# A change to a kernel

A Trainium2 kernel in raw Bass. Each change is traced through the code before it is run; then its result is given, and at the end why.

## The inputs

From the reference program:

~~~python
kernel_name = 'mk_prb_d2_jaxref_r8_f9c1cd'
~~~

The reference program's inputs, by name, type and shape:

~~~text
L0_attn_x: float32 [32, 256, 128]
L0_attn_Wq: float32 [128, 128]
L0_attn_bq: float32 [128]
L0_attn_Wdown: float32 [128, 32]
L0_attn_bdown: float32 [32]
L0_attn_Wup: float32 [32, 256]
L0_attn_bup: float32 [256]
L0_attn_Wout: float32 [128, 128]
L0_attn_bout: float32 [128]
L0_ffn_W_gate: float32 [128, 8]
L0_ffn_W_in: float32 [8, 128, 512]
L0_ffn_b_in: float32 [8, 512]
L0_ffn_W_out: float32 [8, 512, 128]
L0_ffn_b_out: float32 [8, 128]
L1_attn_W_in: float32 [128, 384]
L1_attn_b_in: float32 [384]
L1_attn_k0: float32 [1, 128, 128]
L1_attn_k1: float32 [1, 128, 128]
L1_attn_gamma: float32 [128]
L1_attn_beta: float32 [128]
L1_attn_W_out: float32 [128, 128]
L1_attn_b_out: float32 [128]
L1_ffn_gate_w: float32 [8, 128]
L1_ffn_w1: float32 [8, 128, 512]
L1_ffn_b1: float32 [8, 512]
L1_ffn_w2: float32 [8, 512, 128]
L1_ffn_b2: float32 [8, 128]
~~~

## The kernel

This version passes the check below. Parts that the changes do not touch are left out, as marked.

~~~python
import concourse.bass as bass
from concourse import mybir
from contextlib import ExitStack
P = 128
BATCH, TIME, D = 32, 256, 128
BLKS = TIME // P
NT = BATCH * BLKS
H, DH = 16, 8
LAT = 32
E, HID = 8, 512
MK = HID // P
FT = 256
FR = FT // P
NF = 2 * NT * P // FT + E - 1
NFL = NF
DR = D + 1
FILL = 8
NFILL = -(-NF * FT // (FILL * P))
TOKS = NT * P
TAPS = 128
SCALE = float(DH) ** -0.5
EPS = 1e-5
BIG = 3.0e38
# ... lines 24 to 26 left out
C_END = C_M2 + 1
NTHR = NT * P // FT
# ... lines 29 to 31 left out
WCAT = HID + MK * D + MK
NPAIR = NT // 2
NG = NT // 4
OWN = 15
PVS = OWN - 2
T_FIRST = 14
PER_STEP = 4
def tiles_of(b):
    f0 = PER_STEP * (b - T_FIRST)
    return [f for f in range(max(f0, 0), min(f0 + PER_STEP, NF))]
LAST_STEP = max(NPAIR + 2, T_FIRST + (NF - 1) // PER_STEP)
def mixed_layers(nc, x, consts, w128, w32, rows, moe0, bout0, moe1, bout1, kpad0, kpad1, out):
    fp32, bf16, i32, u32 = mybir.dt.float32, mybir.dt.bfloat16, mybir.dt.int32, mybir.dt.uint32
    ALU, ACT, AX = mybir.AluOpType, mybir.ActivationFunctionType, mybir.AxisListType
    ds = bass.ds
    ctx = ExitStack()
    with ctx:
        def sb(name, shape, dt=fp32):
            return ctx.enter_context(nc.sbuf_tensor(name, shape, dt))
        def sem(name):
            return ctx.enter_context(nc.semaphore(name))
        def dram(name, shape, dt=fp32):
            return nc.dram_tensor(name, shape, dt, kind="Internal").ap()
# ... lines 55 to 59 left out
        X = sb("X", [P, NT, D])
        XN = sb("XN", [P, NT, DR])
        BG = sb("BG", [P, 16384])
        FF = sb("FF", [P, 8736])
        TPB = sb("TPB", [P, 4104])
# ... lines 65 to 94 left out
        iota = cst[:, C_IOTA:C_IOTA + NFL]
        prod = BG[:, 0:8192].rearrange("p (s n) -> p s n", s=2)
        prodv = BG[:, 8192:12288]
        xp = BG[:, 12288:13312].rearrange("p (s n) -> p s n", s=4)
        S = BG[:, 13312:14336].rearrange("p (s n) -> p s n", s=2)
        Mx = BG[:, 14336:14368]
        Sm = BG[:, 14368:14400]
        Rc = BG[:, 14400:14432]
        O = BG[:, 14432:14688]
        On = BG[:, 14688:15456].rearrange("p (s n) -> p s n", s=3)
        OT = BG[:, 15456:15712]
        Y0 = BG[:, 0:8192].rearrange("p (s c n) -> p s c n", s=4, c=8)
        boutf = BG[0:3, 8192:10240].rearrange("p (l n) -> p l n", l=2)
        bout3 = BG[0:3, 10240:11264].bitcast(bf16).rearrange("p (l n) -> p l n", l=2)
        part = BG[0:3, 11264:12288]
        parts = BG[0:3, 4096:5120]
        partb = BG[0:3, 5120:5632].bitcast(bf16)
        V = BG[:, 0:8192]
        X1 = BG[:, 8192:16384]
        R = X1.rearrange("p (j d) -> p j d", d=D)
        X2 = X[:, :, :].rearrange("p j d -> p (j d)")
        Vj = V.rearrange("p (d j) -> p j d", j=NT)
        VX1j = BG[:, :].rearrange("p (d j) -> p j d", j=NT)
        X2j = X2.rearrange("p (d j) -> p j d", j=NT)
        Y1 = X2.rearrange("p (s c n) -> p s c n", s=4, c=8)
        Yr = [Y0, Y1]
        wc = FF[:, 0:4112].rearrange("p (s n) -> p s n", s=4)
        xs = FF[:, 4112:4112 + 4 * FR * DR].rearrange("p (s r n) -> p s r n", s=4, r=FR)
        xsT = FF[:, 5152:5664].rearrange("p (s n) -> p s n", s=2)
        hT = FF[:, 5664:7712].rearrange("p (s m n) -> p s m n", s=2, m=MK)
        ys = FF[:, 7712:8736].rearrange("p (s n) -> p s n", s=4)
        xTr = FF[:, 6688:7712].rearrange("p (s n) -> p s n", s=2)
        rt = [FF[:, i * 512:(i + 1) * 512].rearrange("p (j e) -> p j e", e=E) for i in range(9)]
        rcmp = FF[:, 5120:5120 + NFL * E]
        rws = TPB[0:1, 0:R_END]
        brow = TPB[0:3, 1024:1024 + B_END]
        qkv = TPB[:, 0:3072].rearrange("p (s t n) -> p s t n", s=4, t=2)
        pat = TPB[:, 3072:3072 + FILL * DR]
        patr = pat.rearrange("p (r d) -> p r d", r=FILL)
        tp = [a.rearrange("p (c n) -> p c n", c=8) for a in (TPB[:, 0:2048], TPB[:, 2048:4096], FF[:, 5664:7712])]
        ps = [ctx.enter_context(nc.psum_tensor(f"ps{i}", [P, 512], fp32)) for i in range(8)]
        psH = ps[0:4]
        psT, psY, psQ, psA = ps[4:8]
        psC = [psQ, psA]
        psO, psS = psH[2:4]
        s_x = [sem(f"x_loaded{i}") for i in range(4)]
        s_cst = sem("weights_loaded")
        s_w3 = sem("kv_weights_loaded")
        s_set = sem("setup_done")
        s_wps = sem("fused_weights_psum")
        s_bps = sem("bias_psum")
        s_brow = sem("bias_rows_ready")
        s_b3 = sem("bias_parts_ready")
        s_pst = sem("pool_part_step")
        s_pat = sem("fill_pattern_ready")
        s_zf = [sem(f"sorted_x{n}_filled") for n in range(2)]
        s_v = sem("vector_step")
        s_bf = sem("bout_loaded")
        s_bo3 = sem("bout_split")
        s_bo3st = sem("bout_parts_stored")
        s_var = sem("variance_ready")
        s_rstd = sem("std_ready")
        s_xn = sem("xn_ready")
        s_tr = sem("xn_transposed")
        s_xt = sem("xT_ready")
        s_gate = sem("gate_logits")
        s_xtst = [sem(f"xT_stored{i}") for i in range(2)]
        s_ex = sem("gate_exp")
        s_rin = sem("route_exp_in")
        s_tot = sem("route_totals")
        s_rank = sem("route_counts_in")
        s_rows = sem("row_indices_ready")
        s_route = sem("routed")
        s_sc = sem("rows_scattered")
        s_w = [sem(f"expert_tile_loaded{i}") for i in range(4)]
        s_xs = [sem(f"rows_loaded{i}") for i in range(4)]
        s_XT = sem("rows_transposed")
        s_xsT = sem("xsT_ready")
        s_H = sem("hidden_psum")
        s_gelu = sem("hidden_ready")
        s_Y = sem("expert_out_psum")
        s_yev = sem("expert_out_ready")
        s_ysc = [sem(f"expert_out_scattered{i}") for i in range(4)]
        s_yl = [sem(f"token_outputs_loaded{i}") for i in range(4)]
        s_xp = [sem(f"xp_loaded{i}") for i in range(4)]
        s_qps = sem("qkv_psum")
        s_qkv = sem("qkv_ready")
        s_pp = sem("pool_product_halves")
        s_own = sem("vector_products_ready")
        s_S = sem("scores_psum")
        s_pvp = sem("value_products_ready")
        s_O = sem("heads_psum")
        s_sub = sem("scores_ready")
        s_exp = sem("probs_ready")
        s_pv = sem("values_weighted")
        s_on = sem("heads_ready")
        s_ot = sem("heads_transposed")
        s_otsb = sem("headsT_ready")
        s_ao = sem("attention_out_psum")
        s_xup = sem("attention_added")
        s_scaled = sem("expert_outputs_scaled")
        s_comb = sem("combined")
        s_resst = sem("x1_stored")
        s_resld = sem("x1_loaded")
        s_hg = sem("hn_ready")
        s_htr = sem("hn_transposed")
        s_hT = sem("hT_ready")
        s_pps = sem("projection_psum")
        s_pev = sem("projection_ready")
        s_tp = [sem(f"toeplitz_loaded{i}") for i in range(3)]
        s_cmm = sem("conv_psum")
        s_cev = sem("conv_ready")
        s_cg = sem("conv_gathered")
        s_ctr = sem("conv_transposed")
        s_cT = sem("convT_ready")
        s_ops = sem("conv_out_psum")
        s_oev = sem("conv_out_added")
        s_out = sem("out_stored")
        block = ctx.enter_context(nc.Block())
        x_v = x.rearrange("b (k p) d -> p k b d", p=P)
        out_v = out.rearrange("b (k p) d -> p k b d", p=P)
        sx_v = [t[0:NF * FT, :].rearrange("(f p r) d -> f p (r d)", p=P, r=FR) for t in sorted_x]
        fill_v = [t.rearrange("(c p r) d -> c p (r d)", p=P, r=FILL) for t in sorted_x]
        y_v = [t[0:2 * TOKS, :].rearrange("(p n) d -> p (n d)", p=P) for t in y_d]
        moe, bout_d, kpad = [moe0, moe1], [bout0, bout1], [kpad0, kpad1]
        YW = 8 * 2 * D
        def wait(eng, s, n):
            if n > 0:
                eng.wait_ge(s, n)
        def qk_product(eng, b, t, h0=0, n=H):
            q = qkv[:, b % 4, t, h0 * DH:(h0 + n) * DH].rearrange("p (h e) -> p h e", h=n)
            k = qkv[:, b % 4, t, D:2 * D].rearrange("p (g e) -> p g e", g=H)
            o = t * 2048 + h0 * D
            return eng.tensor_tensor(
                prod[:, b % 2, o:o + n * D].rearrange("p (h g e) -> p h g e", h=n, g=H),
                q[:, :, None, :].to_broadcast([P, n, H, DH]), k[:, None, :, :].to_broadcast([P, n, H, DH]), ALU.mult)
        @block.sync
        def _(sp):
            for c in range(4):
                k, b0 = c // 2, (c % 2) * 16
                sp.dma_start(X[:, c * 16:(c + 1) * 16, :], x_v[:, k, b0:b0 + 16, :]).then_inc(s_x[c], 16)
            xt_pairs = xt_d.rearrange("g p (h n) -> g h p n", h=2)
            def fill(layer, c):
                sp.dma_start(fill_v[layer][c, :, :], pat).then_inc(s_zf[layer], 16)
            def load_xp(m):
                wait(sp, s_qps, 2 * (m - 4) + 2)
                sp.dma_start(xp[:, m % 4, :], xt_pairs[m // 2, m % 2, :, :]).then_inc(s_xp[m % 4], 16)
            sp.wait_ge(s_pat, 1)
            for c in range(NFILL - NG):
                fill(0, c)
            for g in range(NG):
                sp.wait_ge(s_xt, g + 1)
                sp.dma_start(xt_d[g, :, :], xT[:, g % 2, :]).then_inc(s_xtst[g % 2], 16)
                fill(0, NFILL - NG + g)
                if g == 1:
                    for s in range(2):
                        sp.wait_ge(s_xtst[s], 16)
                    for m in range(4):
                        load_xp(m)
            for s in range(2):
                sp.wait_ge(s_xtst[s], 16 * (NG // 2))
            def load_rows(layer, f):
                G = layer * NF + f
                sp.dma_start(xs[:, G % 4, :, :].rearrange("p r n -> p (r n)"), sx_v[layer][f, :, :])\
                    .then_inc(s_xs[G % 4], 16)
            def load_weights(layer, f):
                G = layer * NF + f
                e = sp.value_load(eid[0:1, f:f + 1], min_val=0, max_val=E - 1)
                sp.dma_start(wc[:, G % 4, :], moe[layer][ds(e, 1), :, :].rearrange("a p n -> p (a n)"))\
                    .then_inc(s_w[G % 4], 16)
                sp.dma_start(bo[0:3, G % 4, :], bo3_d[layer][:, ds(e * D, D)]).then_inc(s_w[G % 4], 16)
            def first_tiles(layer):
                sp.wait_ge(s_route, layer + 1)
                for f in range(4):
                    load_weights(layer, f)
                sp.wait_ge(s_sc, 16 * 2 * NT * (layer + 1))
                for f in range(4):
                    load_rows(layer, f)
            def tile_ahead(layer, f):
                sp.wait_ge(s_yev, layer * NF + f - 3)
                load_rows(layer, f)
                load_weights(layer, f)
            def load_outputs(layer):
                for s in range(4):
                    last = max(G for G in range((layer + 1) * NF) if G % 4 == s)
                    sp.wait_ge(s_ysc[s], 32 * (last // 4 + 1))
                for i in range(8):
                    if layer == 0 and i == 0:
                        sp.wait_ge(s_sub, NPAIR)
                    if layer == 1 and i == 0:
                        sp.wait_ge(s_cev, 32)
                    wait(sp, s_comb, 8 * layer + i - 3 if i >= 4 else 0)
                    sp.dma_start(Yr[layer][:, i % 4, :, :].rearrange("p c n -> p (c n)"),
                                 y_v[layer][:, i * YW:(i + 1) * YW]).then_inc(s_yl[i % 4], 16)
# ... lines 289 to 304 left out
            def conv_matrices(cv):
                for n in range(D // 8):
                    N = 16 * cv + n
                    wait(sp, s_cmm, N - 2)
                    if N == 2:
                        sp.wait_ge(s_pps, NT)
                    src = bass.AP(kpad[cv].tensor, n * (8 * 3 * TAPS) + cv, [[1, P], [3 * TAPS, 8], [1, 2 * P]])
                    sp.dma_start(tp[N % 3], src).then_inc(s_tp[N % 3], 16)
# ... lines 313 to 333 left out
        def _(pool):
            psteps = [0]
            def plink(ins):
                psteps[0] += 1
                ins.then_inc(s_pst, 1)
                pool.wait_ge(s_pst, psteps[0])
            def in_three_parts(dst, src, n):
                m1 = cst[0:3, C_M1:C_M1 + 1].to_broadcast([3, n])
                m2 = cst[0:3, C_M2:C_M2 + 1].to_broadcast([3, n])
                plink(pool.tensor_copy(partb[:, 0:n], src))
                plink(pool.tensor_tensor(parts[:, 0:n], partb[:, 0:n], m1, ALU.mult))
                plink(pool.tensor_tensor(part[:, 0:n], parts[:, 0:n], src, ALU.add))
                plink(pool.tensor_copy(partb[:, 0:n], part[:, 0:n]))
                plink(pool.tensor_tensor(parts[:, 0:n], partb[:, 0:n], m2, ALU.mult))
                plink(pool.tensor_tensor(part[:, 0:n], parts[:, 0:n], part[:, 0:n], ALU.add))
                plink(pool.tensor_copy(dst, part[:, 0:n]))
            plink(pool.memset(pat, 0.0))
# ... lines 351 to 356 left out
            in_three_parts(b3[0:3, :], brow, B_END)
            pool.sem_inc(s_b3, 1)
            pool.wait_ge(s_bf, 32)
            for layer in range(2):
                in_three_parts(bout3[:, layer, :], boutf[:, layer, :], E * D)
            for layer in range(2):
                pool.dma_start(bo3_d[layer], bout3[:, layer, :]).then_inc(s_bo3st, 16)
            pool.sem_inc(s_bo3, 1)
            def scatter(layer):
                pool.wait_ge(s_rows, layer + 1)
                pool.wait_ge(s_zf[layer], 16 * NFILL)
                for k in range(2):
                    wait(pool, s_sc, 16 * NT * (2 * layer + k))
                    plink(pool.tensor_copy(XN[:, :, D].bitcast(u32), tags[:, k, :]))
                    for j in range(NT):
                        pool.indirect_dma_start(
                            sorted_x[layer], bass.IndirectOffsetOnAxis(ap=idx[:, k, j:j + 1], axis=0),
                            XN[:, j, :], None).then_inc(s_sc, 16)
            def scatter_outputs(layer, f):
                G = layer * NF + f
                pool.wait_ge(s_yev, G + 1)
                for r in range(FR):
                    pool.indirect_dma_start(
                        y_d[layer], bass.IndirectOffsetOnAxis(ap=yidx[:, G % 4, r:r + 1], axis=0),
                        ys[:, G % 4, r * D:(r + 1) * D], None).then_inc(s_ysc[G % 4], 16)
            scatter(0)
            for b in range(OWN - 1, LAST_STEP + 1):
                late = [f - 3 for f in tiles_of(b) if f >= 3]
                if b + 1 < NPAIR:
                    pool.wait_ge(s_qkv, 2 * (b + 1) + 2)
                    pool.wait_ge(s_pv, b - 1)
                    qk_product(pool, b + 1, 0).then_inc(s_pp, 1)
                for f in late[:2]:
                    scatter_outputs(0, f)
                if b + 1 < NPAIR:
                    pool.wait_ge(s_pv, b)
                    qk_product(pool, b + 1, 1).then_inc(s_pp, 1)
                for f in late[2:]:
# ... lines 395 to 401 left out
        def _(act):
# ... lines 403 to 409 left out
            def copy_xT(layer, g):
                G = layer * NG + g
                act.wait_ge(s_tr, G + 1)
                wait(act, s_gate, G - 1)
                if layer == 0:
                    wait(act, s_xtst[g % 2], 16 * (g // 2))
                act.copy(xT[:, g % 2, :], psH[g % 2][:, :]).then_inc(s_xt, 1)
            def std_dev(n, src, j0, j1):
                act.wait_ge(s_var, n)
                act.activation(sdev[:, j0:j1], src[:, j0:j1], ACT.Sqrt).then_inc(s_rstd, 1)
            def rows_T(layer, f):
                G = layer * NF + f
                act.wait_ge(s_XT, G + 1)
                wait(act, s_H, 2 * (G - 2) + 2)
                act.copy(xsT[:, G % 2, :], psT[:, 0:FT]).then_inc(s_xsT, 1)
            def gelus(layer, f):
                G = layer * NF + f
                wait(act, s_Y, G - 1)
                for m in range(MK):
                    if m % 2 == 0:
                        act.wait_ge(s_H, 2 * G + 1 + m // 2)
                    g = act.activation(hT[:, G % 2, m, :], psH[2 * (G % 2) + m // 2][:, (m % 2) * FT:(m % 2 + 1) * FT],
                                       ACT.Gelu, bias=wc[:, G % 4, HID + MK * D + m:HID + MK * D + m + 1])
                g.then_inc(s_gelu, 1)
            def expert_evac(layer, f):
                G = layer * NF + f
                act.wait_ge(s_Y, G + 1)
                wait(act, s_ysc[G % 4], 32 * (G // 4))
                act.copy(yidx[:, G % 4, :], xs[:, G % 4, :, D].bitcast(u32))
                act.copy(ys[:, G % 4, :], psY[:, 0:FT]).then_inc(s_yev, 1)
            def evac_qkv(m, t, bank=psQ):
                act.wait_ge(s_qps, 2 * m + t + 1)
                if t == 0:
                    wait(act, s_pv, m - 3)
                if m < OWN:
                    act.copy(qkv[:, m % 4, t, 0:2 * D].rearrange("p (a e h) -> p a e h", a=2, e=DH),
# ... lines 446 to 449 left out
                    act.copy(v, vp).then_inc(s_qkv, 1)
                else:
                    act.copy(qkv[:, m % 4, t, :], bank[:, 0:3 * D]).then_inc(s_qkv, 1)
            def pair_heads(b):
                act.wait_ge(s_ot, b + 1)
                wait(act, s_ao, b)
                act.copy(OT, psQ[:, 0:256]).then_inc(s_otsb, 1)
            def pair_exp(b):
                act.wait_ge(s_sub, b + 1)
                act.activation(S[:, b % 2, :], S[:, b % 2, :], ACT.Exp, scale=SCALE).then_inc(s_exp, 1)
            def scale_experts(layer, i):
                act.wait_ge(s_yl[i % 4], 16 * (2 * layer + i // 4 + 1))
                for c in range(8):
                    y1 = Yr[layer][:, i % 4, c, 0:D]
                    t = act.activation(y1, y1, ACT.Copy, scale=wt[:, 0, 8 * i + c:8 * i + c + 1])
                t.then_inc(s_scaled, 1)
# ... lines 466 to 504 left out
            def affine(g):
                s = g % 2
                act.wait_ge(s_htr, g + 1)
                wait(act, s_pps, 4 * (g - 2) + 4)
                if g < 2:
                    act.wait_ge(s_gate, 2 * NG)
                aff = dict(scale=w1s[:, W_GAM:W_GAM + 1], bias=w1s[:, W_BET:W_BET + 1])
                act.activation(xT[:, s, :], psH[s][:, :], ACT.Identity, **aff)
                act.activation(xTr[:, s, :].rearrange("p (k n) -> p k n", k=4),
                               psH[s][:, :].rearrange("p (k n) -> p k n", k=4)[:, :, ::-1],
                               ACT.Identity, **aff).then_inc(s_hT, 1)
# ... lines 516 to 537 left out
            def collect(g):
                wait(act, s_ctr, g - 1)
                act.copy(xg[:, g % 2, :].rearrange("p (j d) -> p j d", j=4), Vj[:, 4 * g:4 * g + 4, :])\
                    .then_inc(s_cg, 1)
            def out_T(g):
                act.wait_ge(s_ctr, g + 1)
                wait(act, s_ops, g - 1)
                act.copy(xT[:, g % 2, :], psH[g % 2][:, :]).then_inc(s_cT, 1)
# ... lines 546 to 554 left out
        def _(pe):
# ... lines 556 to 559 left out
            one = ones[0:1, :]
            pe.matmul(psY[:, 0:D], one, rws[:, R_BQ:R_BQ + D], start=True, stop=True)
            pe.matmul(psY[:, D:3 * D], bdn[:, :], w3s[:, P:P + 2 * D], start=True, stop=False)
            pe.matmul(psY[:, D:3 * D], one, rws[:, R_BUP:R_BUP + 2 * D], start=False, stop=True)
            pe.matmul(psH[2][:, 0:D], one, rws[:, R_BO0:R_BO0 + D], start=True, stop=True)
            pe.matmul(psH[2][:, D:2 * D], one, rws[:, R_BO1:R_BO1 + D], start=True, stop=True)
            pe.matmul(psH[3][:, 0:3 * D], one, rws[:, R_BIN1:R_BIN1 + 3 * D], start=True, stop=True).then_inc(s_bps, 1)
            def transposes_and_gates(layer, wg):
                if layer == 1:
                    pe.wait_ge(s_xup, NPAIR)
                    pe.wait_ge(s_qkv, 2 * NPAIR)
                def gates(g):
                    pe.wait_ge(s_xt, NG * layer + g + 1)
                    for k in range(4):
                        j = 4 * g + k
                        bank, c0 = (psQ, j * E) if j < 48 else (psA, (j - 48) * E)
                        n = min(P, 512 - c0)
                        t = pe.matmul(bank[:, c0:c0 + n], xT[:, g % 2, k * P:(k + 1) * P],
                                      w1s[:, wg:wg + n], start=True, stop=True)
                    t.then_inc(s_gate, 1)
                for g in range(NG):
                    pe.wait_ge(s_xn, NG * layer + g + 1)
                    wait(pe, s_xt, NG * layer + g - 1)
                    for k in range(4):
                        t = pe.transpose(psH[g % 2][:, k * P:(k + 1) * P], XN[:, 4 * g + k, 0:D], ident)
                    t.then_inc(s_tr, 1)
                    if g > 0:
                        gates(g - 1)
                gates(NG - 1)
            def route_counts(layer):
                pe.wait_ge(s_rank, layer + 1)
                pe.matmul(psA[:, 0:E], tri, small[:, 0, :], start=True, stop=True)
                pe.matmul(psA[:, E:2 * E], ones[:, :], small[:, 0, :], start=True, stop=True).then_inc(s_tot, 1)
            def rows_X(layer, f):
                G = layer * NF + f
                pe.wait_ge(s_xs[G % 4], 16 * (G // 4 + 1))
                wait(pe, s_xsT, G)
                for r in range(FR):
                    t = pe.transpose(psT[:, r * P:(r + 1) * P], xs[:, G % 4, r, 0:D], ident)
                t.then_inc(s_XT, 1)
            def hidden(layer, f):
                G = layer * NF + f
                pe.wait_ge(s_w[G % 4], 32 * (G // 4 + 1))
                pe.wait_ge(s_xsT, G + 1)
                wait(pe, s_gelu, G - 1)
                if G == 1:
                    pe.wait_ge(s_sub, OWN)
                    pe.wait_ge(s_on, PVS)
                for m in range(MK):
                    t = pe.matmul(psH[2 * (G % 2) + m // 2][:, (m % 2) * FT:(m % 2 + 1) * FT],
                                  wc[:, G % 4, m * P:(m + 1) * P], xsT[:, G % 2, :], start=True, stop=True)
                    if m % 2 == 1:
                        t.then_inc(s_H, 1)
            def expert_out(layer, f):
                G = layer * NF + f
                pe.wait_ge(s_gelu, G + 1)
                wait(pe, s_yev, G)
                pe.matmul(psY[:, 0:FT].rearrange("p (r d) -> p r d", r=FR), ones3[:, :],
                          bo[:, G % 4, None, :].to_broadcast([P, FR, D]), start=True, stop=False)
                for r in range(FR):
                    for m in range(MK):
                        t = pe.matmul(psY[:, r * P:(r + 1) * P], hT[:, G % 2, m, r * P:(r + 1) * P],
                                      wc[:, G % 4, HID + m * D:HID + (m + 1) * D],
                                      start=False, stop=(r == FR - 1 and m == MK - 1))
                t.then_inc(s_Y, 1)
            def heads_T(b):
                pe.wait_ge(s_on, b + 1)
                pe.wait_ge(s_qkv, 2 * min(b + 5, NPAIR))
                wait(pe, s_otsb, b)
                for t in range(2):
                    i = pe.transpose(psQ[:, t * P:(t + 1) * P], On[:, b % 3, t * P:(t + 1) * P], ident)
                i.then_inc(s_ot, 1)
            def heads_out(b):
                pe.wait_ge(s_otsb, b + 1)
                wait(pe, s_xup, b)
                pe.matmul(psA[:, 0:256].rearrange("p (t d) -> p t d", t=2), ones3[:, :],
                          b3[:, None, B_O0:B_O0 + D].to_broadcast([P, 2, D]), start=True, stop=False)
                for t in range(2):
                    i = pe.matmul(psA[:, t * P:(t + 1) * P], OT[:, t * P:(t + 1) * P],
                                  w1s[:, W_O0:W_O0 + D], start=False, stop=(t == 1))
                i.then_inc(s_ao, 1)
            def sum_products(b):
                pe.wait_ge(s_own, b + 1)
                wait(pe, s_sub, b)
                pr = prod[:, b % 2, :].rearrange("p (t e n) -> p e t n", t=2, e=DH)
                for e in range(DH):
                    t = pe.matmul(psS[:, :].rearrange("p (t n) -> p t n", t=2), ident, pr[:, e, :, :],
                                  start=(e == 0), stop=(e == DH - 1))
                t.then_inc(s_S, 1)
            def sum_values(b):
                pe.wait_ge(s_pvp, b + 1)
                wait(pe, s_on, b)
                pv = prodv.rearrange("p (i n) -> p i n", i=DH)
                for i in range(DH):
                    t = pe.matmul(psO[:, :], ident, pv[:, i, :], start=(i == 0), stop=(i == DH - 1))
                t.then_inc(s_O, 1)
            def qkv_tile(m, t, bank=psQ):
                if t == 0:
                    pe.wait_ge(s_xp[m % 4], 16 * (m // 4 + 1))
                wait(pe, s_qkv, 2 * m + t)
                wait(pe, s_otsb, m - 4)
                pe.matmul(bank[:, 0:3 * D], ones3[:, :], b3[:, B_QKV:B_QKV + 3 * D], start=True, stop=False)
                pe.matmul(bank[:, 0:3 * D], xp[:, m % 4, t * P:(t + 1) * P], wqkv[:, :], start=False, stop=True)\
                    .then_inc(s_qps, 1)
            transposes_and_gates(0, W_G0)
            pe.wait_ge(s_set, 2)
            pe.wait_ge(s_b3, 1)
            for m in range(2):
                for t in range(2):
                    qkv_tile(m, t, psT)
            route_counts(0)
            sum_products(0)
            pe.wait_ge(s_route, 1)
            for b in range(LAST_STEP + 1):
                tiles = tiles_of(b)
                if b == T_FIRST:
                    rows_X(0, 0)
                for c in range(max(len(tiles), 3)):
                    if c < len(tiles) and tiles[c] + 1 < NF:
                        rows_X(0, tiles[c] + 1)
                    if c == 0 and 2 <= b < PVS + 2:
                        sum_values(b - 2)
                    if c == 0 and 3 <= b < NPAIR + 3:
                        heads_T(b - 3)
                    if c < len(tiles):
                        hidden(0, tiles[c])
                    if c in (1, 2) and b + 2 < NPAIR:
                        qkv_tile(b + 2, c - 1)
                    if c == 1 and 3 <= b < NPAIR + 3:
                        heads_out(b - 3)
                    if c == 2 and b + 1 < OWN:
                        sum_products(b + 1)
                    if c < len(tiles) and tiles[c] > 0:
                        expert_out(0, tiles[c] - 1)
                    if c < len(tiles) and tiles[c] == NF - 1:
                        expert_out(0, NF - 1)
            transposes_and_gates(1, W_G1)
            def hn_T(g):
                pe.wait_ge(s_hg, g + 1)
                wait(pe, s_hT, g - 1)
                for k in range(4):
                    t = pe.transpose(psH[g % 2][:, k * P:(k + 1) * P], xg[:, g % 2, k * P:(k + 1) * P], ident)
                t.then_inc(s_htr, 1)
            def project(g):
                pe.wait_ge(s_hT, g + 1)
                for k in range(4):
                    wait(pe, s_pev, 4 * g + k - 1)
                    bank = psH[2 + k % 2]
                    pe.matmul(bank[:, 0:3 * D], ones3[:, :], b3[:, B_IN1:B_IN1 + 3 * D], start=True, stop=False)
                    for q, src in ((0, xT), (2, xT), (1, xTr)):
                        t = pe.matmul(bank[:, q * D:(q + 1) * D], src[:, g % 2, k * P:(k + 1) * P],
                                      w1s[:, W_IN1 + q * D:W_IN1 + (q + 1) * D], start=False, stop=(q == 1))
                    t.then_inc(s_pps, 1)
            hn_T(0)
            for g in range(NG):
                if g == 3:
                    route_counts(1)
                if g + 1 < NG:
                    hn_T(g + 1)
                project(g)
            pe.wait_ge(s_pev, NT)
            def convolution(cv):
                diag = P if cv == 0 else 0
                for n in range(D // 8):
                    N = 16 * cv + n
                    pe.wait_ge(s_tp[N % 3], 16 * (N // 3 + 1))
                    wait(pe, s_cev, N - 1)
                    for k in range(8):
                        col, bank = 512 * n + 64 * k, psC[n % 2]
                        n0, n1 = (2 * NT, NT + NT // 2) if k < 7 else (NT, NT // 2)
                        c0 = k * NT + NT // 2
                        pe.matmul(bank[:, k * NT:k * NT + n0], tp[N % 3][:, k, diag:diag + P], V[:, col:col + n0],
                                  start=True, stop=False)
                        t = pe.matmul(bank[:, c0:c0 + n1], tp[N % 3][:, k, P - diag:2 * P - diag], V[:, col:col + n1],
                                      start=False, stop=True)
                    t.then_inc(s_cmm, 1)
            pe.wait_ge(s_rows, 2)
            convolution(0)
            pe.wait_ge(s_cev, 16)
            convolution(1)
            rows_X(1, 0)
# ... lines 741 to 747 left out
            def out_tiles_T(g):
                pe.wait_ge(s_cg, g + 1)
                wait(pe, s_cT, g - 1)
                for k in range(4):
                    t = pe.transpose(psH[g % 2][:, k * P:(k + 1) * P], xg[:, g % 2, k * P:(k + 1) * P], ident)
                t.then_inc(s_ctr, 1)
            def out_project(g):
                pe.wait_ge(s_cT, g + 1)
                wait(pe, s_oev, g - 1)
                bank = psH[2 + g % 2]
                pe.matmul(bank[:, :].rearrange("p (k d) -> p k d", k=4), ones3[:, :],
                          b3[:, None, B_O1:B_O1 + D].to_broadcast([P, 4, D]), start=True, stop=False)
                for k in range(4):
                    t = pe.matmul(bank[:, k * P:(k + 1) * P], xT[:, g % 2, k * P:(k + 1) * P],
                                  w1s[:, W_O1:W_O1 + D], start=False, stop=(k == 3))
                t.then_inc(s_ops, 1)
# ... lines 764 to 769 left out
        def _(dve):
            steps = [0]
            def mark(ins):
                steps[0] += 1
                ins.then_inc(s_v, 1)
                return steps[0]
            def link(ins):
                dve.wait_ge(s_v, mark(ins))
            def stats_of(src, j0, j1, loads=False):
                for j in range(j0, j1):
                    if loads and j % 16 == 0:
                        dve.wait_ge(s_x[j // 16], 16)
                    t = dve.bn_stats(stats[:, j, :], src[:, j, :])
                link(t)
            def variance(j0, j1):
                me, qe, mo, qo = (stats[:, j0:j1, i] for i in (1, 2, 4, 5))
                mn, rv, vr, tm = (a[:, j0:j1] for a in (mean, rawv, var, tmp))
                dve.tensor_tensor(mn, me, mo, ALU.add)
                link(dve.tensor_tensor(tm, me, mo, ALU.subtract))
                dve.tensor_tensor(rv, qe, qo, ALU.add)
                link(dve.tensor_tensor(tm, tm, tm, ALU.mult))
                dve.tensor_scalar(mn, mn, 0.5, None, ALU.mult)
                link(dve.tensor_scalar(tm, tm, 0.25, None, ALU.mult))
                link(dve.scalar_tensor_tensor(out=rv, in0=rv, scalar=1.0 / D, in1=tm, op0=ALU.mult, op1=ALU.add))
                dve.tensor_scalar(vr, rv, 1.0, EPS, ALU.mult, ALU.add).then_inc(s_var, 1)
            def inverse_root(dst, src, n, j0, j1):
                ds_, sr, tm, sd = (a[:, j0:j1] for a in (dst, src, tmp, sdev))
                dve.wait_ge(s_var, n)
                dve.wait_ge(s_rstd, n)
                link(dve.reciprocal(ds_, sd))
                return ds_, sr, tm
            def newton(r, v, t):
                link(dve.tensor_tensor(t, r, r, ALU.mult))
                link(dve.tensor_tensor(t, t, v, ALU.mult))
                link(dve.tensor_scalar(t, t, -0.5, 1.5, ALU.mult, ALU.add))
                link(dve.tensor_tensor(r, r, t, ALU.mult))
            def normalise(j0, j1):
                for j in range(j0, j1):
                    t = dve.tensor_scalar(XN[:, j, 0:D], X[:, j, :], mean[:, j:j + 1], rstd[:, j:j + 1],
                                          ALU.subtract, ALU.mult)
                    if j % 4 == 3:
                        t.then_inc(s_xn, 1)
# ... lines 812 to 814 left out
            def bt(ap, n):
                return ap[:, :, None].to_broadcast([P, NT, n])
            def be(ap):
                return ap[:, None, :].to_broadcast([P, NT, E])
            def route_scores(layer):
                dve.wait_ge(s_gate, NG * (layer + 1))
                dst = rt_L if layer == 0 else rt_X
                dve.tensor_copy(dst[:, 0:48, :], psQ[:, 0:48 * E].rearrange("p (j e) -> p j e", e=E))
                link(dve.tensor_copy(dst[:, 48:NT, :], psA[:, 0:16 * E].rearrange("p (j e) -> p j e", e=E)))
                if layer == 1:
                    link(dve.tensor_reduce(m1, rt_X, AX.X, ALU.max))
                    link(dve.tensor_tensor(rt_X, rt_X, bt(m1, E), ALU.subtract))
                    dve.sem_inc(s_rin, 1)
            def route_softmax():
                dve.wait_ge(s_ex, 2)
                link(dve.tensor_reduce(m1, rt_X, AX.X, ALU.add))
                link(dve.reciprocal(m2, m1))
                link(dve.tensor_tensor(rt_L, rt_X, bt(m2, E), ALU.mult))
            def route_best(n):
                m, k, oh = ((m1, k1, oh1), (m2, k2, oh2))[n]
                link(dve.tensor_reduce(m, rt_L, AX.X, ALU.max))
                link(dve.tensor_tensor(t0, rt_L, bt(m, E), ALU.is_equal))
                link(dve.tensor_tensor(t0, t0, be(rank8), ALU.mult))
                link(dve.tensor_reduce(k, t0, AX.X, ALU.max))
                link(dve.tensor_tensor(oh, be(rank8), bt(k, E), ALU.is_equal))
                if n == 0:
                    link(dve.tensor_scalar(t1, oh, BIG, None, ALU.mult))
                    link(dve.tensor_tensor(rt_L, rt_L, t1, ALU.subtract))
            def route_weights(layer):
                if layer == 0:
                    link(dve.tensor_tensor(ta, m2, m1, ALU.subtract))
                    dve.sem_inc(s_rin, 1)
                    dve.wait_ge(s_ex, 1)
                    link(dve.tensor_scalar(tb, ta, 1.0, None, ALU.add))
                    link(dve.reciprocal(wt[:, 0, :], tb))
                    link(dve.tensor_tensor(wt[:, 1, :], ta, wt[:, 0, :], ALU.mult))
                else:
                    link(dve.tensor_tensor(ta, m1, m2, ALU.add))
                    link(dve.tensor_scalar(ta, ta, 1e-9, None, ALU.add))
                    link(dve.reciprocal(tb, ta))
                    dve.tensor_tensor(wt[:, 0, :], m1, tb, ALU.mult)
                    link(dve.tensor_tensor(wt[:, 1, :], m2, tb, ALU.mult))
            def route_ranks():
                link(dve.tensor_tensor(Mk, oh1, oh2, ALU.add))
                for e in range(E):
                    sc = dve.tensor_tensor_scan(C[:, :, e], ones[:, 0:NT], Mk[:, :, e], 0.0, ALU.mult, ALU.add)
                link(sc)
                dve.tensor_copy(small[:, 0, :], C[:, NT - 1, :]).then_inc(s_rank, 1)
            def route_offsets(layer):
                dve.wait_ge(s_tot, layer + 1)
                link(dve.tensor_copy(small[:, 1:3, :].rearrange("p a e -> p (a e)"), psA[:, 0:2 * E]))
                cmp = rcmp[:, 0:E * NTHR].rearrange("p (e q) -> p e q", e=E)
                link(dve.tensor_tensor(cmp, tot[:, :, None].to_broadcast([P, E, NTHR]),
                                       thr[:, None, :].to_broadcast([P, E, NTHR]), ALU.is_gt))
                link(dve.tensor_reduce(nt, cmp, AX.X, ALU.add))
                link(dve.tensor_tensor_scan(end, ones[:, 0:E], nt, 0.0, ALU.mult, ALU.add))
                link(dve.tensor_tensor(off, end, nt, ALU.subtract))
                link(dve.tensor_scalar(off, off, float(FT), -1.0, ALU.mult, ALU.add))
                link(dve.tensor_tensor(off, off, base, ALU.add))
                link(dve.tensor_tensor(C, C, be(off), ALU.add))
            def route_rows():
                for k, oh in ((0, oh1), (1, oh2)):
                    link(dve.tensor_tensor(t0, C, oh, ALU.mult))
                    link(dve.tensor_reduce(ta, t0, AX.X, ALU.add))
                    link(dve.tensor_copy(idx[:, k, :], ta))
                dve.sem_inc(s_rows, 1)
                ecmp = rcmp[:, 0:NFL * E].rearrange("p (f e) -> p f e", e=E)
                link(dve.tensor_tensor(ecmp, iota[:, :, None].to_broadcast([P, NFL, E]),
                                       end[:, None, :].to_broadcast([P, NFL, E]), ALU.is_ge))
                ef = rt_L.rearrange("p j e -> p (j e)")[:, 0:NFL]
                link(dve.tensor_reduce(ef, ecmp, AX.X, ALU.add))
                dve.tensor_scalar(eid[:, :], ef, float(E - 1), None, ALU.min).then_inc(s_route, 1)
            def own_product(b):
                dve.wait_ge(s_qkv, 2 * b + 2)
                n = DH // 2
                for t in range(2):
                    for e0 in (0, n):
                        q = qkv[:, b % 4, t, e0 * H:(e0 + n) * H].rearrange("p (e h) -> p e h", e=n)
                        k = qkv[:, b % 4, t, D + e0 * H:D + (e0 + n) * H].rearrange("p (e g) -> p e g", e=n)
                        o = t * 2048 + e0 * H * H
                        i = dve.tensor_tensor(
                            prod[:, b % 2, o:o + n * H * H].rearrange("p (e h g) -> p e h g", e=n, h=H),
                            q[:, :, :, None].to_broadcast([P, n, H, H]), k[:, :, None, :].to_broadcast([P, n, H, H]),
                            ALU.mult)
                i.then_inc(s_own, 1)
            def scores(b):
                S3 = S[:, b % 2, :].rearrange("p (n g) -> p n g", g=H)
                if b < OWN:
                    dve.wait_ge(s_S, b + 1)
                    raw = psS[:, :].rearrange("p (n g) -> p n g", g=H)
                else:
                    dve.wait_ge(s_pp, 2 * (b - OWN) + 2)
                    link(dve.tensor_reduce(S[:, b % 2, :], prod[:, b % 2, :].rearrange("p (n d) -> p n d", d=DH),
                                           AX.X, ALU.add))
                    raw = S3
                wait(dve, s_sub, b)
                link(dve.tensor_reduce(Mx, raw, AX.X, ALU.max))
                dve.tensor_tensor(S3, raw, Mx[:, :, None].to_broadcast([P, 2 * H, H]), ALU.subtract).then_inc(s_sub, 1)
            def add_heads(b):
                dve.wait_ge(s_ao, b + 1)
                xv = X[:, 2 * b:2 * b + 2, :].rearrange("p a d -> p (a d)")
                dve.tensor_tensor(xv, xv, psA[:, 0:256], ALU.add).then_inc(s_xup, 1)
            def pair_sums(b):
                dve.wait_ge(s_exp, b + 1)
                return mark(dve.tensor_reduce(Sm, S[:, b % 2, :].rearrange("p (n g) -> p n g", g=H), AX.X, ALU.add))
            def scale_heads(b, heads):
                wait(dve, s_ot, b - 2)
                dve.tensor_tensor(On[:, b % 3, :].rearrange("p (n e) -> p n e", e=DH), heads.rearrange("p (n e) -> p n e", e=DH),
                                  Rc[:, :, None].to_broadcast([P, 2 * H, DH]), ALU.mult).then_inc(s_on, 1)
            def weighted_for_pe(b):
                summed = pair_sums(b)
                wait(dve, s_O, b)
                for t in range(2):
                    v = qkv[:, b % 4, t, 2 * D:3 * D].rearrange("p (g e) -> p g e", g=H)
                    sc = S[:, b % 2, t * 256:(t + 1) * 256].rearrange("p (h g) -> p g h", h=H)
                    pv = prodv.rearrange("p (g t h e) -> p t g h e", g=H, t=2, h=H)
                    for g0 in (0, H // 2):
                        n, g1 = H // 2, g0 + H // 2
                        i = dve.tensor_tensor(pv[:, t, g0:g1, :, :],
                                              sc[:, g0:g1, :, None].to_broadcast([P, n, H, DH]),
                                              v[:, g0:g1, None, :].to_broadcast([P, n, H, DH]), ALU.mult)
                        i.then_inc(s_pvp, 1) if (t, g0) == (1, H // 2) else None
                dve.wait_ge(s_v, summed)
                mark(dve.reciprocal(Rc, Sm))
                dve.wait_ge(s_pvp, b + 1)
                dve.sem_inc(s_pv, 1)
            def finish_heads(b):
                dve.wait_ge(s_O, b + 1)
                link(dve.tensor_copy(O, psO[:, 0:256]))
                link(dve.tensor_tensor(O, O, psO[:, 256:512], ALU.add))
                scale_heads(b, O)
            def weighted(b):
                summed = pair_sums(b)
                for t in range(2):
                    v = qkv[:, b % 4, t, 2 * D:3 * D].rearrange("p (e g) -> p e g", e=DH)
                    for h0 in (0, H // 2):
                        n, o, so = H // 2, t * 2048 + h0 * D, t * 256 + h0 * H
                        i = dve.tensor_tensor(
                            prodv[:, o:o + n * D].rearrange("p (h e g) -> p h e g", h=n, e=DH),
                            S[:, b % 2, so:so + n * H].rearrange("p (h g) -> p h g", h=n)[:, :, None, :]
                            .to_broadcast([P, n, DH, H]),
                            v[:, None, :, :].to_broadcast([P, n, DH, H]), ALU.mult)
                i.then_inc(s_pv, 1)
                dve.wait_ge(s_v, summed)
                inverted = mark(dve.reciprocal(Rc, Sm))
                dve.wait_ge(s_pv, b + 1)
                reduced = mark(dve.tensor_reduce(O, prodv.rearrange("p (n g) -> p n g", g=H), AX.X, ALU.add))
                dve.wait_ge(s_v, max(inverted, reduced))
                scale_heads(b, O)
            def combine(layer, dst, i):
                dve.wait_ge(s_yl[i % 4], 16 * (2 * layer + i // 4 + 1))
                y = Yr[layer][:, i % 4, :, :]
                for c in range(8):
                    j = 8 * i + c
                    t = dve.scalar_tensor_tensor(out=dst[:, j, :], in0=y[:, c, D:2 * D], scalar=wt[:, 1, j:j + 1],
                                                 in1=dst[:, j, :], op0=ALU.mult, op1=ALU.add)
                link(t)
                dve.wait_ge(s_scaled, 8 * layer + i + 1)
                dv = dst[:, 8 * i:8 * i + 8, :]
                dve.tensor_tensor(dv, dv, y[:, :, 0:D], ALU.add).then_inc(s_comb, 1)
                dve.wait_ge(s_comb, 8 * layer + i + 1)
            dve.memset(ones[:, :], 1.0)
            dve.memset(b3[:, :], 0.0)
            dve.memset(bo[:, :, :], 0.0)
            link(dve.memset(ones3[:, :], 0.0))
            link(dve.memset(ones3[0:3, :], 1.0))
            dve.wait_ge(s_w3, 16)
            dve.tensor_copy(bdn[:, :], w3s[:, P + 2 * D:P + 2 * D + 1].to_broadcast([LAT, P])).then_inc(s_set, 1)
            half = NT // 2
            stats_of(X, 0, half, loads=True)
            variance(0, half)
            dve.wait_ge(s_wps, 1)
            dve.tensor_copy(wqkv[:, 0:D], w1s[:, W_Q:W_Q + D])
            def kv_columns(dst, src):
                kv = src.rearrange("p (g e) -> p g e", g=H)
                dve.tensor_copy(dst[:, D:2 * D].rearrange("p (g e) -> p g e", g=H), kv[:, :, 0:DH])
                dve.tensor_copy(dst[:, 2 * D:3 * D].rearrange("p (e g) -> p g e", e=DH), kv[:, :, DH:2 * DH])
            kv_columns(wqkv, psT[:, 0:2 * D])
            dve.wait_ge(s_bps, 1)
            dve.tensor_copy(brow[:, 0:D], psY[0:3, 0:D])
            kv_columns(brow, psY[0:3, D:3 * D])
            dve.tensor_copy(brow[:, B_O0:B_O0 + 2 * D], psH[2][0:3, 0:2 * D])
            link(dve.tensor_copy(brow[:, B_IN1:B_IN1 + 3 * D], psH[3][0:3, 0:3 * D]))
            dve.sem_inc(s_brow, 1)
            dve.sem_inc(s_set, 1)
            stats_of(X, half, NT, loads=True)
            variance(half, NT)
            for n in range(2):
                newton(*inverse_root(rstd, var, n + 1, n * half, (n + 1) * half))
                normalise(n * half, (n + 1) * half)
            own_product(0)
            route_scores(0)
            route_best(0)
            route_best(1)
            route_ranks()
            route_offsets(0)
            route_rows()
            route_weights(0)
            dve.wait_ge(s_bo3st, 32)
            for b in range(NPAIR + 1):
                if b + 1 < OWN:
                    own_product(b + 1)
                if b < NPAIR:
                    scores(b)
                if 2 <= b < PVS + 2:
                    finish_heads(b - 2)
                if b >= 1:
                    (weighted_for_pe if b - 1 < PVS else weighted)(b - 1)
                if b >= 3:
                    add_heads(b - 3)
            for b in range(NPAIR - 2, NPAIR):
                add_heads(b)
            dve.wait_ge(s_xup, NPAIR)
            for q in range(4):
                for i in (2 * q, 2 * q + 1):
                    combine(0, X, i)
                stats_of(X, 16 * q, 16 * q + 16)
                variance(16 * q, 16 * q + 16)
                newton(*inverse_root(rstd, var, 3 + q, 16 * q, 16 * q + 16))
                normalise(16 * q, 16 * q + 16)
            link(dve.tensor_tensor(rhn[:, :], rstd[:, :], rstd[:, :], ALU.mult))
            link(dve.tensor_tensor(rhn[:, :], rhn[:, :], rawv[:, :], ALU.mult))
            link(dve.tensor_scalar(var[:, :], rhn[:, :], 1.0, EPS, ALU.mult, ALU.add))
            dve.sem_inc(s_var, 1)
            newton(*inverse_root(rhn, var, 7, 0, NT))
            def hn_group(g):
                wait(dve, s_htr, g - 1)
                for k in range(4):
                    j = 4 * g + k
                    t = dve.tensor_scalar(xg[:, g % 2, k * D:(k + 1) * D], XN[:, j, 0:D], rhn[:, j:j + 1], None, ALU.mult)
                t.then_inc(s_hg, 1)
# ... lines 1046 to 1052 left out
            def conv_gate(cv, n, gate):
                dve.wait_ge(s_cmm, 16 * cv + n + 1)
                sl = slice(512 * n, 512 * n + 512)
                dve.tensor_tensor(V[:, sl], psC[n % 2][:, :], gate[:, sl], ALU.mult).then_inc(s_cev, 1)
# ... lines 1057 to 1062 left out
            for i in range(8):
                rv = R[:, 8 * i:8 * i + 8, :]
                t = dve.tensor_tensor(rv, rv, XN[:, 8 * i:8 * i + 8, 0:D], ALU.add)
            link(t)
            def block_out(g):
                dve.wait_ge(s_ops, g + 1)
                rv = R[:, 4 * g:4 * g + 4, :].rearrange("p a d -> p (a d)")
                dve.tensor_tensor(rv, rv, psH[2 + g % 2][:, :], ALU.add).then_inc(s_oev, 1)
            for i in range(8):
                block_out(2 * i)
# ... lines 1073 to 1075 left out
def kernel(**inputs):
# ... lines 1077 to 1081 left out
    consts = _np.concatenate([
        _np.eye(P), _np.triu(_np.ones((P, P)), 1), _np.tile(_np.arange(E, 0, -1), (P, 1)),
        _np.tile(FT * _np.arange(NTHR), (P, 1)), _np.tile(_np.arange(NFL), (P, 1)),
        -1.0 * (_np.arange(P)[:, None] >= [[1, 2]])], 1).astype(_np.float32)
    def experts(w_in, b_in, w_out):
        return _np.concatenate([w_in, w_out.reshape(E, MK, P, D).transpose(0, 2, 1, 3).reshape(E, P, MK * D),
                                b_in.reshape(E, MK, P).transpose(0, 2, 1)], 2)
    def padded(k):
        return _np.pad(k, ((0, 0), (TAPS, TAPS)))
# ... lines 1091 to 1108 left out
    args = [nc.dram_tensor(k, v.shape, _mybir.dt.from_np(v.dtype), kind="ExternalInput").ap()
            for k, v in arrays.items()]
    out = nc.dram_tensor("out_0", (BATCH, TIME, D), _mybir.dt.float32, kind="ExternalOutput").ap()
# ... lines 1112 to 1114 left out
~~~

## The check

Each version is built for the chip and then run in the instruction-level simulator with its race detector on. The run must end, and the outputs must be finite and agree with the reference within bounds. A version can fail by a data race, a semaphore race, a deadlock, NaN or inf, wrong values, a read of memory that it has not written, or a refusal by the build. The simulator fills memory that was never written with NaN and refuses most reads of bytes that still belong to an earlier tile.

## Change 1, to the kernel above

~~~diff
--- before.py
+++ after.py
@@ -182,7 +182,6 @@
         s_pp = sem("pool_product_halves")
         s_own = sem("vector_products_ready")
         s_S = sem("scores_psum")
-        s_pvp = sem("value_products_ready")
         s_O = sem("heads_psum")
         s_sub = sem("scores_ready")
         s_exp = sem("probs_ready")
@@ -647,7 +646,7 @@
                                   start=(e == 0), stop=(e == DH - 1))
                 t.then_inc(s_S, 1)
             def sum_values(b):
-                pe.wait_ge(s_pvp, b + 1)
+                pe.wait_ge(s_pv, b + 1)
                 wait(pe, s_on, b)
                 pv = prodv.rearrange("p (i n) -> p i n", i=DH)
                 for i in range(DH):
@@ -933,15 +932,12 @@
                         i = dve.tensor_tensor(pv[:, t, g0:g1, :, :],
                                               sc[:, g0:g1, :, None].to_broadcast([P, n, H, DH]),
                                               v[:, g0:g1, None, :].to_broadcast([P, n, H, DH]), ALU.mult)
-                        i.then_inc(s_pvp, 1) if (t, g0) == (1, H // 2) else None
+                i.then_inc(s_pv, 1)
                 dve.wait_ge(s_v, summed)
-                mark(dve.reciprocal(Rc, Sm))
-                dve.wait_ge(s_pvp, b + 1)
-                dve.sem_inc(s_pv, 1)
+                link(dve.reciprocal(Rc, Sm))
             def finish_heads(b):
                 dve.wait_ge(s_O, b + 1)
-                link(dve.tensor_copy(O, psO[:, 0:256]))
-                link(dve.tensor_tensor(O, O, psO[:, 256:512], ALU.add))
+                link(dve.tensor_reduce(O, psO[:, :].rearrange("p (i n) -> p n i", i=2), AX.X, ALU.add))
                 scale_heads(b, O)
             def weighted(b):
                 summed = pair_sums(b)
~~~

### Trace

1. The diff, hunk by hunk.
 - Hunk 1 removes semaphore `s_pvp`.
 - Hunk 2 makes PE's `sum_values(b)` wait for `s_pv >= b + 1` before reading `prodv`.
 - Hunk 3, in `weighted_for_pe`: the last multiply increments `s_pv`, `mark(reciprocal)` becomes `link(reciprocal)`, and the wait on `s_pvp` and the `sem_inc` go.
 - Hunk 4, in `finish_heads`: a copy and an add over bank `psO` (ps[2]) become one `tensor_reduce` into `O`.

2. Are all uses of `s_pvp` gone? The printed uses were the definition, `sum_values`, the increment and the DVE wait. All four are removed. Omitted lines cannot be inspected.

3. Which multiply carries the increment? `i.then_inc(s_pv, 1)` stands at the level of `for t in range(2)`, so it runs once, on `i` for t=1, g0=8. Four multiplies write `prodv`. VectorE is a strict FIFO per the Trainium skill's PSUM page, and an increment attached to an engine instruction fires on its completion. The old `s_pvp` increment sat on the same instruction. The fourth multiply completes behind the other three, each starting after its predecessor's pipe drains.

4. Counts of `s_pv`. b=0 gives 1, and `sum_values(0)` waits for 1. b=6 gives 7, and PE waits for 7. b=12 (the last, PVS=13) gives 13, and PE waits for 13. Then `weighted(13)` increments to 14 and waits for `b + 1` = 14. Only DVE increments it, once per pair, so no wait can be met by another pair's increment.

5. Does `s_pv` now fire too early for its other waiters? It does not cover the reciprocal.
 - `evac_qkv` waits for `m - 3` to reuse `qkv[:, m % 4]`. For m=6 that is 3, meaning `weighted_for_pe(2)` has read slot 2. Those reads are the multiplies, and `own_product(2)` precedes them on DVE. The function is partly left out, but the printed wait needs nothing from Rc.
 - Pool at b=14 waits for 13, then writes `prod[:, 1]`. Its last reader is PE's `sum_products(13)`. DVE's `scores(13)` waits for `s_S` 14 in trip 13, before `weighted_for_pe(12)` in that trip issues the increment to 13. That is ordered.
 - At b=15 Pool waits for 14, from `weighted(13)` in trip 14, after `scores(14)` waited for `s_S` 15. `prod[:, 0]` is free.
 - At b=16 it waits for 15; `scores(15)` linked its reduction of `prod[:, 1]` before that. Closed.

6. Rc and Sm. `pair_sums` writes Sm, `dve.wait_ge(s_v, summed)` precedes the reciprocal, and `link` now waits for Rc itself. `scale_heads(b)` reads Rc in the following trip, after that wait. The skill warns that DRAIN does not protect a same-engine read after write; the semaphore here does. The next reciprocal overwrites Rc only after `scale_heads(b-1)`, behind `pair_sums(b)` and its `summed` wait, which an in-order engine reaches after that read is complete.

7. Does the removed `s_pvp` wait on DVE leave S or `prodv` unprotected? The linked reciprocal follows all four multiplies, so its completion covers them. `scores(b + 2)` writes S[b % 2] a trip later. `prodv` is rewritten after `wait(dve, s_O, b)`. For `weighted(13)` there is no such wait, but trip 14 runs `finish_heads(12)` first, which waits for `s_O` 13. Ordered.

8. Is the reduction right? `pv` is laid out (g t h e), 256 elements per g. PE adds eight chunks of 512, so psO[0:256] holds even g and psO[256:512] odd g. `"p (i n) -> p n i", i=2` gives [P,256,2]; reducing X yields O[n] = psO[n] + psO[256+n], shape [P,256]. That is the old sum. One fp32 PSUM input and an fp32 SBUF output are legal for VectorE, and the access stays inside one 2 KiB bank. The strided read costs only speed.

9. Hazards around psO. `dve.wait_ge(s_O, b + 1)` precedes the reduction. PE's `sum_values(b+1)` waits for `s_on` b+1, raised by `scale_heads(b)` after the linked reduction. `hidden` for G=1 reuses ps[2] after `s_on` 13. No bank collision. O's read in `scale_heads` follows the link.

10. A cycle? PE at step 2 waits for `s_pv` 1, produced in DVE trip 1 by multiplies needing `s_exp` 1 and qkv pair 0, neither of which needs `sum_values(0)`. At step 14 it waits for 13, from DVE trip 13, whose `finish_heads(11)` needs `sum_values(11)` from PE step 13. No cycle; the increment comes earlier than the old `sem_inc`.

11. Nothing found stands. The riskiest access is PE's read of `prodv` under `s_pv`, closed by `i.then_inc(s_pv, 1)` on the final multiply and `pe.wait_ge(s_pv, b + 1)`. The forecast is a pass.

Verdict before the run: it passes the check (chance of passing: 95 in 100).

### Result

The version passed the check.

## Why change 1 passed

A near version was refused by the build:

~~~text
AssertionError: tensor_tensor: in0 and in1 cannot both be in PSUM; an instruction reads at most one non-scalar input from PSUM (copy one to SBUF first)
  line 1108, in kernel: mixed_layers(nc, *args, out)
  line 768, in mixed_layers: @block.vector
  line 1016, in _: finish_heads(b - 2)
  line 940, in finish_heads: link(dve.tensor_tensor(O, psO[:, 0:256], psO[:, 256:512], ALU.add))
~~~

From that version to this one:

~~~diff
--- before.py
+++ after.py
@@ -938,5 +938,5 @@
             def finish_heads(b):
                 dve.wait_ge(s_O, b + 1)
-                link(dve.tensor_tensor(O, psO[:, 0:256], psO[:, 256:512], ALU.add))
+                link(dve.tensor_reduce(O, psO[:, :].rearrange("p (i n) -> p n i", i=2), AX.X, ALU.add))
                 scale_heads(b, O)
             def weighted(b):
~~~

The riskiest edit in the lines shown is `finish_heads`, which must add the two 256-column halves of bank `psO` in one VectorE instruction. The near version used `tensor_tensor(O, psO[:, 0:256], psO[:, 256:512], ALU.add)`. The build refused it: "in0 and in1 cannot both be in PSUM". The PSUM skill page gives the same limit, at most one tensor input from PSUM per VectorE instruction, and says that a second one is read as zeros with no error.

This version reads the bank as the single input of `tensor_reduce`. The view `"p (i n) -> p n i", i=2` has shape [128, 256, 2]. Reducing its last axis gives `psO[n] + psO[256+n]`, the same sum as the earlier copy and add, into the fp32 SBUF tensor `O`.

Order also holds. `dve.wait_ge(s_O, b + 1)` comes before the read. `link` makes the result complete before `scale_heads` reads it. `wait(pe, s_on, b)` keeps PE from overwriting the bank early. The final multiply still signals PE, now through `s_pv`, and `link(dve.reciprocal(Rc, Sm))` covers `Rc`. The simulator passed this version; a chip run is not run.

The trace in hindsight. Step 8 decided it: one PSUM input, an SBUF output and the same 256 sums. Step 3 has a false clause, "each starting after its predecessor's pipe drains": the VectorE page says a next op that is not held starts earlier, and these multiplies all start at partition 0. The order there rests on the in-order queue and on the increment attached to the fourth multiply, the same place as the old `s_pvp` increment. Step 1 miscounts the diff: it has three hunks, and the `finish_heads` edit that it calls hunk 4 is part of the third. Nothing rests on that count. The counts 1, 7, 13 and 14 for `s_pv` recount correctly. Step 2 rests partly on left-out lines for remaining uses of `s_pvp`, and step 5 on the partly printed `evac_qkv`. The pass settles both doubts, the one about `evac_qkv` for the simulator only.

To carry over. When a copy and an add out of PSUM are fused into one VectorE instruction, count its non-scalar PSUM inputs, then check that the rearranged view of a single-input reduction pairs the same elements.
